# A change to a kernel

A Trainium2 kernel in raw Bass. Each change is traced through the code before it is run; then its result is given, and at the end why.

## The inputs

From the reference program:

~~~python
kernel_name = 'mk_xattn_ffn_d1_seqx_r4_3c2c3c'
~~~

The reference program's inputs, by name, type and shape:

~~~text
x: float32 [16, 256, 256]
ctx_1024: float32 [16, 256, 256]
L0_xattn_ifgate_w: float32 [16, 768]
L0_xattn_ifgate_b: float32 [16]
L0_xattn_outnorm_w: float32 [256]
L0_ffn_w1_w: float32 [1024, 256]
L0_ffn_w1_s: float32 [1024]
L0_ffn_w2_w: float32 [1024, 256]
L0_ffn_w2_s: float32 [1024]
L0_ffn_h1_w: float32 [1024, 1024]
L0_ffn_h1_s: float32 [1024]
L0_ffn_h2_w: float32 [1024, 1024]
L0_ffn_h2_s: float32 [1024]
L0_ffn_w3_w: float32 [256, 1024]
L0_ffn_w3_s: float32 [256]
~~~

## The kernel

This version passes the check below. Parts that the changes do not touch are left out, as marked.

~~~python
from contextlib import ExitStack
import numpy as np
import concourse.bass as bass
from concourse import mybir
ALU = mybir.AluOpType
ACT = mybir.ActivationFunctionType
AX = mybir.AxisListType
F32 = mybir.dt.float32
F32R = mybir.dt.float32r
BF16 = mybir.dt.bfloat16
I32 = mybir.dt.int32
P = 128
BATCH, SEQ, DIM = 16, 256, 256
HEADS, DH = 8, 32
HID = 1024
TILES = SEQ // P
CH = DIM // P
KH = HID // P
ROWGRP = P // DH
DV = DH + 1
# ... lines 21 to 23 left out
SCORE_SCALE = float(1.0 / np.sqrt(DH))
# ... lines 25 to 27 left out
W = 2
PAIRS = BATCH // W
NT = W * SEQ
Q = W * TILES
BH = W * HEADS
UNIT = 1024
N_W1 = CH * HID // UNIT
UNIT_W1, UNIT_W2 = 0, N_W1
UNIT_H1 = 2 * N_W1
UNIT_H2 = UNIT_H1 + KH
UNIT_W3 = UNIT_H2 + KH
UNITS = UNIT_W3 + KH * DIM // UNIT
COLS = UNITS * UNIT
LOADS = ((0, 2), (0, 2), (1, 2), (1, 2), (1, 1), (1, 3), (2, 4), (2, 4), (3, 2))
LAYERS = 4
GELU = 4
STAGE = 4
RAW = 4
ROW_G, ROW_FLOOR, ROW_CHUNK = 0, 32, 64
# ... lines 47 to 53 stand in the diff
GATE_STEPS = 3
SCAN_STEPS = 6
RESIDUAL_STEPS = 3
MASK_STEPS = W * CH
EXP_STEPS = W * CH
SMAT_STEPS = W * ROWGRP
def build(nc, x, x_t, ctx_tok, ctx_t, gate_w, gate_b, outnorm_w, w_cols, scales, w3_s, out):
    with ExitStack() as stack:
        def sb(name, shape, dt=F32):
            return stack.enter_context(nc.sbuf_tensor(name, shape, dt))
        def sem(name):
            return stack.enter_context(nc.semaphore(name))
        x1_kept = nc.dram_tensor("x1_kept", [PAIRS, P, CH, NT], F32, kind="Internal").ap()
        z2_kept = nc.dram_tensor("z2_kept", [PAIRS, P, CH, NT], F32, kind="Internal").ap()
# ... lines 68 to 70 left out
        wgt = sb("wgt", [P, COLS], F32R)
        h_hi = [sb(f"h_hi{n}", [P, KH, NT], F32R) for n in range(2)]
        h_lo = [sb(f"h_lo{n}", [P, KH, NT], F32R) for n in range(2)]
        z2_hi, z2_lo = h_hi[1][:, 0:CH], h_lo[1][:, 0:CH]
        decay = sb("decay", [P, BH * SEQ])
        stage = decay
        h_sq = decay[:, 0:Q * DIM]
        work = sb("work", [P, GELU, NT])
        xs = [sb(f"xs{n}", [P, Q, DIM]) for n in range(2)]
        z = sb("z", [P, Q, DIM])
        zT_buf = sb("zT", [P, CH, NT])
        ctxT_buf = sb("ctxT", [P, CH, NT])
        v_aug = sb("v_aug", [P, Q, HEADS, DV])
        rows = sb("rows", [ROWS, SEQ])
        state = sb("state", [P, W * HEADS * DV])
        num = sb("num", [P, Q * HEADS * DV])
        cols = sb("cols", [P, TILES, ROWS])
        e_cols = sb("e_cols", [P, TILES, 2, BH])
        floor = sb("floor", [P, W, TILES, HEADS])
        k_wt = num[:, 0:W * HEADS * DH].rearrange("p (b h d) -> p b h d", b=W, d=DH)
        heads = num[:].rearrange("p (n e) -> p n e", e=DV)
        gw_in = num[:, 512:512 + 3 * CH * 2 * HEADS].rearrange("p (c g) -> p c g", g=2 * HEADS)
        z2 = num[:, 0:Q * DIM].rearrange("p (q d) -> p q d", q=Q)
        z2_turned = num[:, 0:Q * DIM].rearrange("p (c n) -> p c n", c=CH)
        w3s = sb("w3s", [P, CH])
        gw_wide = sb("gw_wide", [P, 2 * CH * 2 * ROW_FLOOR])
        ident_half = num[:, 672:672 + P // 2].bitcast(BF16)
        future_half = num[:, 736:736 + P // 2].bitcast(BF16)
        gw_plain = gw_wide[:].rearrange("p (c g) -> p c g", g=2 * ROW_FLOOR)
# ... lines 100 to 106 stand in the diff
        gb_in = sb("gb_in", [GATE_COLS, 1])
        gb = sb("gb", [GATE_COLS, 1])
        stats = sb("stats", [P, Q, 6])
        mv = sb("mv", [P, Q, 2])
        minus_mean = sb("minus_mean", [P, Q])
        moments = [sb(f"moments{n}", [P, 2, Q]) for n in range(2)]
        nw = sb("nw", [P, 4, Q])
        rms = sb("rms", [P, 4, Q * HEADS])
        den = sb("den", [P, 2, Q * HEADS])
        inexact = sb("inexact", [P, UNITS])
        inexact_sum = sb("inexact_sum", [P, 1])
        general = sb("general", [1, 1], I32)
        ones = sb("ones", [P, 1])
        ps_f = stack.enter_context(nc.psum_tensor("ps_f", [P, 4, NT], F32))
        ps_a = stack.enter_context(nc.psum_tensor("ps_a", [P, 4, NT], F32))
# ... lines 122 to 154 left out
        s_near_first = sem("s_near_first")
# ... lines 156 to 160 left out
        s_ident = sem("s_ident")
# ... lines 162 to 203 left out
        s_state = sem("s_state")
        s_pv = sem("s_pv")
        s_farmm = sem("s_farmm")
        s_far = sem("s_far")
# ... lines 208 to 216 left out
        s_norm2 = sem("s_norm2")
        s_z2 = sem("s_z2")
        s_z2T = sem("s_z2T")
        s_z2hi = sem("s_z2hi")
        s_z2lo = sem("s_z2lo")
        s_a = sem("s_a")
        s_ab = sem("s_ab")
        s_silu = sem("s_silu")
        s_hf = sem("s_hf")
        s_hi1 = sem("s_hi1")
        s_lo1 = sem("s_lo1")
        s_mm = sem("s_mm")
        s_gelu = sem("s_gelu")
# ... lines 230 to 236 stand in the diff
        s_tail_y = sem("s_tail_y")
        s_tail_out = [sem(f"s_tail_out{n}") for n in range(CH)]
        def first(j):
            return isinstance(j, int) and j == 0
        def zT(j):
            return work[:, 0:CH] if first(j) else zT_buf[:]
        def ctxT(j):
            return work[:, CH:2 * CH] if first(j) else ctxT_buf[:]
        def moment_spread(k):
            per_token = z[:].rearrange("p q d -> p (q d)").rearrange("p (k t q) -> p k q t", k=2, q=Q)[:, k]
            return per_token.rearrange("p (o q) t -> p o q t", o=1).to_broadcast([P, CH, Q, P])
        def by_tile(a):
            return a.rearrange("p c (q t) -> p c q t", q=Q)
        def plain(j):
            return j < W
        gate_strips = decay[:, Q * DIM:Q * DIM + P]
        f_row = state[0:BH, 0:SEQ]
# ... lines 254 to 259 stand in the diff
        mixed = z[:].rearrange("p q d -> p (q d)")
        keys_part = zT_buf[0:GATE_COLS, 0, 0:SEQ]
        CENTRED = (2, 3)
        def gate_of(j):
            return ps_a[:, 3, 0:SEQ] if isinstance(j, int) and j == 1 else gate_out
        def x1_first(q):
            return ps_f[:, q, 0:DIM]
        def x_landed(j):
            return s_xin[j % 2], 16 * (j // 2 + j % 2)
        def spread_out(h):
            return ps_f[:, h // 2, h % 2 * SEQ:(h % 2 + 1) * SEQ]
        def score_out(j, b, rowgrp):
            return ps_f[:, rowgrp] if first(j) and b else ps_a[:, rowgrp]
        def value_out(j, b, t):
            if first(j):
                return (ps_f if b else ps_a)[:, 2 + t, 0:HEADS * DV]
            return ps_a[:, 2 + b, 0:HEADS * DV]
# ... lines 277 to 285 left out
        def score_tiles(b):
            return decay[:, b * HEADS * SEQ:(b + 1) * HEADS * SEQ].rearrange("p (c r n) -> p c r n", c=CH, r=ROWGRP)
        def decay_of(b, h, t):
            at = ((b * HEADS + h) * TILES + t) * P
            return decay[:, at:at + P]
        ORDER = [u for n in range(N_W1) for u in (UNIT_W1 + n, UNIT_W2 + n)] + list(range(UNIT_H1, UNITS))
        PER_SLOT = [len(range(n, UNITS, STAGE)) for n in range(STAGE)]
        def weights_in(eng, layer):
            eng.wait_ge(s_wgt[layer], 16 * sum(n == layer for n, _ in LOADS))
# ... lines 295 to 310 left out
        def _(sp):
# ... lines 312 to 318 left out
            def spread_moments(n, turn):
# ... lines 320 to 326 left out
                sp.dma_start(z[:].rearrange("p q d -> p (q d)"),
                             rows_out.rearrange("(o k) p q -> o (k p q)", o=1).to_broadcast([P, 2 * NT])).then_inc(s_moments_in[n], 16)
            def load_xT(j):
                sp.wait_ge(s_farmm, j)
                sp.dma_start(zT(j), x_t[j]).then_inc(s_xT, 16)
# ... lines 332 to 341 left out
            def sort_gates(j):
# ... lines 343 to 350 left out
                by_head = gate_rows.rearrange("(b t y) n -> b y t n", b=W, t=TILES)
                for k, r0 in enumerate((ROW_G, ROW_FLOOR)):
                    for b in range(W):
                        at = slice(r0 + b * HEADS, r0 + (b + 1) * HEADS)
                        sp.dma_start(gates_in[at].rearrange("h (t n) -> h t n", t=TILES), by_head[b, k * HEADS:(k + 1) * HEADS])\
# ... lines 356 to 361 left out
            def spread_max(j):
# ... lines 363 to 368 left out
                for b in range(W):
                    part = slice(b * HEADS, (b + 1) * HEADS)
                    sp.dma_start(decay[:, b * HEADS * SEQ:(b + 1) * HEADS * SEQ].rearrange("p (h t) -> p h t", h=HEADS),
                                 m_rows[part].rearrange("(o h) t -> o h t", o=1).to_broadcast([P, HEADS, SEQ]))\
# ... lines 373 to 376 left out
            def keep_z2(j):
                if first(j):
# ... lines 379 to 385 left out
            def store_last(i):
                left = slice(0, SEQ)
# ... lines 388 to 391 left out
                right = slice(SEQ, NT)
# ... lines 393 to 400 left out
            sp.dma_start(xs[0][:, 0:TILES], x[0][:, 0:TILES]).then_inc(s_x_first[0], 16)
# ... lines 402 to 407 left out
            sp.dma_start(gain_b[:], outnorm_w.to_broadcast([P, DIM])).then_inc(s_gain, 16)
# ... lines 409 to 451 left out
            def general_path(i):
                g = PAIRS + i
                sp.wait_ge(s_out, 16 * g)
                sp.sem_inc(s_alone, 1)
                sp.dma_start(resident_turned(0), x1_kept[bass.ds(i, 1)].rearrange("b p c n -> (b p) c n")).then_inc(s_x1in, 16)
                sp.sem_inc(s_alone, 1)
                sp.dma_start(z2_turned, z2_kept[bass.ds(i, 1)].rearrange("b p c n -> (b p) c n")).then_inc(s_z2in, 16)
                for q, u in enumerate(ORDER):
# ... lines 460 to 465 left out
                    sp.sem_inc(s_alone, 1)
# ... lines 467 to 469 left out
                sp.sem_inc(s_alone, 1)
                sp.dma_start(out[bass.ds(i, 1)].rearrange("b p c n -> (b p) c n"), resident_turned(0)).then_inc(s_out, 16)
                sp.wait_ge(s_out, 16 * g + 16)
                sp.sem_inc(s_alone, 1)
            if_general(sp, general_path, flag)
        @block.gpsimd
        def _(pool):
            pool.memset(gb_in[:], 0.0).then_inc(s_gb0, 1)
            def load_weights(loads):
                for n in loads:
                    layer, units = LOADS[n]
                    start = sum(u for _, u in LOADS[:n]) * UNIT
                    part = slice(start, start + units * UNIT)
# ... lines 483 to 496 left out
            def weigh_keys(j):
# ... lines 498 to 500 left out
                reuse(pool, s_z2kept, 16 * j)
                for b in range(W):
                    w = e_cols[:, 0, 1, b * HEADS:(b + 1) * HEADS].rearrange("p (h o) -> p h o", o=1).to_broadcast([P, HEADS, DH])
                    last = pool.tensor_tensor(k_wt[:, b], v_aug[:, b * TILES, :, 0:DH], w, ALU.mult)
                last.then_inc(s_kwt, 1)
            def first_gain():
                pool.wait_ge(s_gain, 17)
                pool.wait_ge(s_qk, W)
                gain = gain_b[:].rearrange("p (h d) -> p h d", d=DH)
                for q, ready in enumerate((s_near_first, s_num_first, s_near, s_num)):
                    if q == TILES:
                        pool.wait_ge(s_floored, 1)
                    pool.wait_ge(ready, 1)
                    src = heads.rearrange("p (q h) e -> p q h e", q=Q)[:, q, :, 0:DH]
# ... lines 515 to 536 stand in the diff
            weigh_keys(0)
            load_weights((4,))
            place_sorted_gate_weights()
            pool.wait_ge(s_gain, 16)
            pool.tensor_scalar(gain_b[:], gain_b[:], 1.0, None, ALU.add).then_inc(s_gain, 1)
            first_gain()
            load_weights((5, 6, 7, 8))
            for j in range(1, PAIRS):
                weigh_keys(j)
            def general_path(i):
                pool.sem_inc(s_alone, 1)
            if_general(pool, general_path)
        @block.scalar
        def _(act):
            def take_zT(j):
                source = ps_a[:, 0:CH]
                if first(j):
                    act.wait_ge(s_zT_first, 1)
                    act.activation(zT(j)[:, 0], source[:, 0], ACT.Copy).then_inc(s_zTe_first, 1)
                    act.wait_ge(s_zT, 1)
                    act.activation(zT(j)[:, 1], source[:, 1], ACT.Copy).then_inc(s_zTe, 1)
                    return
                act.wait_ge(s_zT, j + 1)
                act.activation(zT(j), source, ACT.Copy).then_inc(s_zTe, 1)
# ... lines 561 to 584 left out
            def decay_cols(j):
                act.wait_ge(s_cols, j + 1)
                reuse(act, s_num, j)
                for k, r0 in enumerate((ROW_FLOOR, ROW_CHUNK)):
                    last = act.activation(e_cols[:, :, k, :], cols[:, :, r0:r0 + BH], ACT.Exp)
                last.then_inc(s_ecols, 1)
            def decays(j, b):
                for n in range(CH * b, CH * (b + 1)):
                    act.wait_ge(s_mask, MASK_STEPS * j + n + 1)
                    part = decay[:, n * ROWGRP * SEQ:(n + 1) * ROWGRP * SEQ]
                    act.activation(part, part, ACT.Exp, scale=-1.0).then_inc(s_exp, 1)
            def first_decays(c):
                act.wait_ge(s_mask, 2 * c + 2)
                part = decay[:, c * ROWGRP * SEQ:(c + 1) * ROWGRP * SEQ]
                act.activation(part, part, ACT.Exp, scale=-1.0).then_inc(s_exp, 1)
            def masked_decays(bank):
                act.wait_ge(s_spread, HEADS // 2 + bank + 1)
                for h in (2 * bank, 2 * bank + 1):
                    for t in range(TILES):
# ... lines 604 to 608 left out
            def first_near(b, done):
                act.wait_ge(s_pv, TILES * (b + 1))
                near = value_out(0, b, 0)
                act.activation(num[:].rearrange("p (b t e) -> p b t e", b=W, t=TILES)[:, b, 0], near, ACT.Copy).then_inc(done, 1)
                squares = h_sq.rearrange("p (b t h d) -> p b t h d", b=W, t=TILES, h=HEADS)[:, b, 0]
                act.activation(squares, near.rearrange("p (h e) -> p h e", e=DV)[:, :, 0:DH], ACT.Square).then_inc(s_square, 1)
            def first_num_square():
                act.wait_ge(s_num, 1)
                squares = h_sq.rearrange("p (b t h d) -> p b t h d", b=W, t=TILES, h=HEADS)[:, :, 1]
                both = heads.rearrange("p (b t h) e -> p b t h e", b=W, t=TILES)[:, :, 1, :, 0:DH]
                act.activation(squares, both, ACT.Square).then_inc(s_square, 1)
            def take_near(j):
                dst = num[:].rearrange("p (b t e) -> p b t e", b=W, t=TILES)[:, :, 0]
                act.wait_ge(s_pv, Q * j + W)
                act.activation(dst, ps_a[:, 2:4, 0:HEADS * DV], ACT.Copy).then_inc(s_near, 1)
# ... lines 624 to 640 left out
            def take_z2(j):
                if first(j):
                    act.wait_ge(s_z2T_first, 1)
                    act.activation(z2_hi[:, 0], ps_a[:, 0], ACT.Copy).then_inc(s_z2hi_first, 1)
                    act.wait_ge(s_z2T, 1)
                    act.activation(z2_hi[:, 1], ps_a[:, 1], ACT.Copy).then_inc(s_z2hi, 1)
# ... lines 647 to 652 left out
            def copy_first_z2():
                act.activation(z2_turned, ps_a[:, 0:CH], ACT.Copy).then_inc(s_z2_taken, 1)
            def take_x1T(j):
                act.wait_ge(s_x1turn, j + 1)
                if not first(j):
                    act.wait_ge(s_norm2, NORM_STEPS * (j - 1) + 1)
                act.activation(resident_turned(j), ps_a[:, 0:CH], ACT.Copy).then_inc(s_x1T, 1)
# ... lines 660 to 677 left out
            def batch(i, a_stage, g_stage):
                j, g = i + 1, i + 2
                for m in range(KH):
# ... lines 681 to 683 left out
                    if first(i) and m == 1:
                        copy_first_z2()
                    if first(i) and m == 3:
# ... lines 687 to 689 left out
                if a_stage:
# ... lines 691 to 693 left out
                for m in range(KH):
                    gelu(i, 0, m)
                    if a_stage and m == 5:
                        take_near(j)
                for m in range(KH):
# ... lines 699 to 704 left out
                    if a_stage and m == 4:
# ... lines 706 to 708 left out
                if a_stage:
                    take_z2(j)
            act.dma_start(xs[0][:, TILES:Q], x[0][:, TILES:Q]).then_inc(s_x_first[1], 16)
# ... lines 712 to 750 left out
        def _(dve):
# ... lines 752 to 756 left out
            def rsqrt(chain, base, tile, n):
                v, half, prod, y = (tile[:, k, 0:n] for k in range(4))
                link(chain, base, dve.tensor_scalar(half.bitcast(I32), v.bitcast(I32), 1, None, ALU.logical_shift_right))
                link(chain, base, dve.tensor_scalar(y.bitcast(I32), half.bitcast(I32), -1.0, float(RSQRT_SEED), ALU.mult, ALU.add))
                for _ in range(3):
                    link(chain, base, dve.tensor_tensor(prod, y, y, ALU.mult))
                    link(chain, base, dve.scalar_tensor_tensor(prod, prod, -0.5, v, ALU.mult, ALU.mult))
                    link(chain, base, dve.scalar_tensor_tensor(y, prod, 1.5, y, ALU.add, ALU.mult))
            def newton(tile, n, done=None):
                v, half, prod, y = (tile[:, k, 0:n] for k in range(4))
                link(s_lead, 0, dve.tensor_tensor(prod, y, y, ALU.mult))
                link(s_lead, 0, dve.scalar_tensor_tensor(prod, prod, -0.5, v, ALU.mult, ALU.mult))
                refined = dve.scalar_tensor_tensor(y, prod, 1.5, y, ALU.add, ALU.mult)
# ... lines 770 to 774 left out
            def first_norm_stats(src):
                for q in range(Q):
                    dve.wait_ge(s_x_first[q // TILES], 16)
# ... lines 778 to 783 left out
            def first_norm_apply(root, src, dst, done):
                dve.wait_ge(s_root, root + 1)
                newton(nw, Q)
                for q in range(Q):
                    dve.tensor_scalar(dst[:, q], src[:, q], mv[:, q, 0:1], nw[:, 3, q:q + 1], ALU.subtract, ALU.mult).then_inc(done, 1)
                dve.wait_ge(done, Q)
            def norm_stats(chain, j, src):
# ... lines 791 to 795 left out
                if not isinstance(j, int):
                    dve.sem_inc(s_alone, 1)
# ... lines 798 to 804 left out
            def norm_apply(j, src, dst, done):
                for q in range(Q):
                    last = dve.tensor_scalar(dst[:, q], src[:, q], mv[:, q, 0:1], nw[:, 3, q:q + 1], ALU.subtract, ALU.mult)
# ... lines 808 to 823 left out
            def norm_in_place(j):
                dve.wait_ge(s_moments_in[0], 16 * (j - W) + 16)
                dve.wait_ge(s_xT, 16 * (j - W) + 16)
                dve.tensor_tensor(by_tile(zT(j)), by_tile(zT(j)), moment_spread(0), ALU.subtract).then_inc(s_xT_centred, 1)
                dve.wait_ge(s_xT_centred, j - W + 1)
                dve.tensor_tensor(by_tile(zT(j)), by_tile(zT(j)), moment_spread(1), ALU.mult).then_inc(s_zTe, 1)
            def norm_2_stats(j, src):
                norm_stats(s_norm2, j, src)
            def norm_2_turned(j):
# ... lines 833 to 836 left out
                dve.tensor_tensor(by_tile(z2_turned), by_tile(z2_turned), moment_spread(1), ALU.mult).then_inc(s_z2, 1)
# ... lines 838 to 842 left out
            def shift_g(j):
# ... lines 844 to 847 left out
                dve.scalar_tensor_tensor(g, g, CAP, f, ALU.mult, ALU.add).then_inc(s_scan, 1)
# ... lines 849 to 859 left out
            def offsets(j):
# ... lines 861 to 865 left out
                dve.tensor_scalar(rows[ROW_CHUNK:ROWS, P:SEQ], m[:, P:SEQ], -1.0, c, ALU.mult, ALU.add).then_inc(s_scan, 1)
            def first_masks():
                dve.wait_ge(s_cols, 1)
                for h in range(HEADS):
                    dve.wait_ge(s_spread, h // 2 + 1)
                    for t in range(TILES):
# ... lines 872 to 876 left out
            def masks(j):
                dve.wait_ge(s_cols, j + 1)
                for b in range(W):
                    dve.wait_ge(s_mall[b], 16 * j)
                    for c in range(CH):
                        for h in range(c * ROWGRP, (c + 1) * ROWGRP):
                            for t in range(TILES):
# ... lines 884 to 887 left out
                        last.then_inc(s_mask, 1)
            def floors(j):
                dve.wait_ge(s_ecols, j + 1)
                e = e_cols[:, :, 0, :].rearrange("p t (b h) -> p b t h", b=W)
                for b in range(W):
                    last = dve.tensor_scalar(floor[:, b], e[:, b], BACKEND_EPS, None, ALU.add)
                last.then_inc(s_floor, 1)
            def weigh_scores(j, b):
                for r in FIRST_WEIGHED if first(j) else range(ROWGRP):
                    dve.wait_ge(s_qk, W * j + b + 1)
                    dve.wait_ge(s_exp, EXP_STEPS * j + CH * (b + 1))
                    s = score_tiles(b)[:, :, r]
                    dve.scalar_tensor_tensor(s, score_out(j, b, r).rearrange("p (c n) -> p c n", c=CH), SCORE_SCALE, s, ALU.mult, ALU.mult)\
# ... lines 901 to 916 stand in the diff
                dst = num[:].rearrange("p (b t e) -> p b t e", b=W, t=TILES)[:, :, 1]
                dve.tensor_tensor(dst, ps_a[:, 2:4, 0:HEADS * DV], state[:].rearrange("p (b n) -> p b n", b=W), ALU.add)\
                   .then_inc(s_num, 1)
            def first_num(b):
                if b == 0:
                    dve.wait_ge(s_gw_whole, 2)
                dve.wait_ge(s_far, 1)
                dve.wait_ge(s_pv, TILES * (b + 1))
                dst = num[:].rearrange("p (b t e) -> p b t e", b=W, t=TILES)[:, b, 1]
                far = state[:].rearrange("p (b n) -> p b n", b=W)[:, b]
                dve.tensor_tensor(dst, value_out(0, b, 1), far, ALU.add).then_inc(s_num if b else s_num_first, 1)
                dve.wait_ge(s_num if b else s_num_first, 1)
            def first_reduce(t):
                dve.wait_ge(s_square, W + t)
                squares = h_sq.rearrange("p (b t h d) -> p b t h d", b=W, t=TILES, h=HEADS)[:, :, t]
                sums = rms[:, 2].rearrange("p (b t h) -> p b t h", b=W, t=TILES)[:, :, t]
                link(s_lead, 0, dve.tensor_reduce(sums, squares, AX.X, ALU.add))
            def first_residual():
                dve.wait_ge(s_zT, 2)
                for q in range(Q):
                    at = slice(q * HEADS, (q + 1) * HEADS)
                    per_head = den[:, 0, at].rearrange("p (h o) -> p h o", o=1).to_broadcast([P, HEADS, DH])
                    dve.wait_ge(s_gained, q + 1)
                    dve.tensor_tensor(mixed.rearrange("p (n d) -> p n d", d=DH)[:, at], gained.rearrange("p (n d) -> p n d", d=DH)[:, at],
                                      per_head, ALU.mult).then_inc(s_mixed, 1)
            def keep_first_x1(half):
                dve.wait_ge(s_mixed, Q)
                dve.wait_ge(s_x1, Q)
                at = slice(half * TILES, (half + 1) * TILES)
                dve.tensor_tensor(xs[0][:, at], z[:, at], xs[0][:, at], ALU.add).then_inc(s_resid, 1 + half)
            def first_norm_2_stats():
# ... lines 948 to 955 left out
                dve.tensor_scalar(minus_mean[:], mv[:, :, 0], -1.0, None, ALU.mult).then_inc(s_mean, 1)
            def first_norm_2_apply():
                dve.wait_ge(s_root, 3)
                newton(nw, Q, s_norm_root)
                for q in range(Q):
                    if q not in CENTRED:
                        dve.tensor_scalar(z2[:, q], x1_first(q), mv[:, q, 0:1], nw[:, 3, q:q + 1], ALU.subtract, ALU.mult).then_inc(s_z2_first, 1)
            def first_divide():
                total = heads[:, :, DH]
                dve.wait_ge(s_near, 1)
                dve.wait_ge(s_floor, 1)
                link(s_lead, 0, dve.scalar_tensor_tensor(den[:, 0], total, -1.0, total, ALU.mult, ALU.max))
# ... lines 968 to 971 left out
            def first_mix():
                link(s_lead, 0, dve.tensor_tensor(rms[:, 2], rms[:, 2], den[:, 1], ALU.mult))
                link(s_lead, 0, dve.scalar_tensor_tensor(rms[:, 2], rms[:, 2], 1.0 / DH, den[:, 1], ALU.mult, ALU.mult))
# ... lines 975 to 977 left out
                link(s_lead, 0, dve.tensor_tensor(den[:, 0], rms[:, 3], den[:, 1], ALU.mult))
            def mix_divide(j):
                count[s_mix] = 0
                base = MIX_STEPS * (j - 1)
                total = heads[:, :, DH]
# ... lines 983 to 985 left out
                link(s_mix, base, dve.scalar_tensor_tensor(den[:, 0], total, -1.0, total, ALU.mult, ALU.max))
# ... lines 987 to 989 left out
            def mix_square(j):
                base = MIX_STEPS * (j - 1)
                sq = h_sq.rearrange("p (n d) -> p n d", d=DH)
                link(s_mix, base, dve.tensor_tensor(sq, heads[:, :, 0:DH], heads[:, :, 0:DH], ALU.mult))
                link(s_mix, base, dve.tensor_reduce(rms[:, 2], sq, AX.X, ALU.add))
                link(s_mix, base, dve.tensor_tensor(rms[:, 2], rms[:, 2], den[:, 1], ALU.mult))
                link(s_mix, base, dve.scalar_tensor_tensor(rms[:, 2], rms[:, 2], 1.0 / DH, den[:, 1], ALU.mult, ALU.mult))
                link(s_mix, base, dve.tensor_scalar(rms[:, 0], rms[:, 2], RMS_EPS, None, ALU.add))
            def mix_rsqrt(j):
                base = MIX_STEPS * (j - 1)
                rsqrt(s_mix, base, rms, Q * HEADS)
                link(s_mix, base, dve.tensor_tensor(den[:, 0], rms[:, 3], den[:, 1], ALU.mult))
                assert count[s_mix] == MIX_STEPS
            def residual(j):
                n = RESIDUAL_STEPS * j
                h = heads[:, :, 0:DH]
                per_head = den[:, 0].rearrange("p (h o) -> p h o", o=1).to_broadcast([P, Q * HEADS, DH])
                dve.tensor_tensor(h, h, per_head, ALU.mult).then_inc(s_resid, 1)
                dve.wait_ge(s_resid, n + 1)
                split = h.rearrange("p (q h) d -> p q h d", q=Q)
                gain = gain_b[:].rearrange("p (o h d) -> p o h d", o=1, d=DH).to_broadcast([P, Q, HEADS, DH])
                dve.tensor_tensor(split, split, gain, ALU.mult).then_inc(s_resid, 1)
                dve.wait_ge(s_resid, n + 2)
                dve.wait_ge(*x_landed(j))
                kept = xs[j % 2][:].rearrange("p q (h d) -> p (q h) d", d=DH)
                dve.tensor_tensor(kept, h, kept, ALU.add).then_inc(s_resid, 1)
                dve.wait_ge(s_resid, n + 3)
            def take_z2(j):
                if first(j):
                    dve.wait_ge(s_z2hi_first, 1)
                    dve.tensor_tensor(z2_lo[:, 0], ps_a[:, 0], z2_hi[:, 0].bitcast(F32), ALU.subtract).then_inc(s_z2lo_first, 1)
                    dve.wait_ge(s_z2hi, 1)
                    dve.tensor_tensor(z2_lo[:, 1], ps_a[:, 1], z2_hi[:, 1].bitcast(F32), ALU.subtract).then_inc(s_z2lo, 1)
# ... lines 1023 to 1025 left out
            def swiglu(i, m):
# ... lines 1027 to 1032 left out
                dve.scalar_tensor_tensor(work[:, 2 + m % 2], ps_f[:, bank], scl[:, 1, m:m + 1], work[:, m % 2],
                                         ALU.mult, ALU.mult).then_inc(s_hf, 1)
# ... lines 1035 to 1041 left out
            def finish(i):
                kept = resident_turned(i)
                if first(i):
# ... lines 1045 to 1049 left out
                for c in range(CH):
                    dve.wait_ge(s_ymm, CH * i + c + 1)
                    dve.scalar_tensor_tensor(kept[:, c], ps_f[:, (turn_of(i) + c) % 4], w3s[:, c:c + 1], kept[:, c],
                                             ALU.mult, ALU.add).then_inc(s_y, 1)
            def decide():
                dve.wait_ge(s_inexact_all, 1)
                dve.tensor_scalar(general[:], ps_a[0:1, 0, 0:1], 0.0, None, ALU.is_gt).then_inc(s_general, 1)
            def finish_last(i):
                kept = resident_turned(i)
                dve.wait_ge(s_x1kept, 16 * i + 16)
                for n, (ready, count, c, at, done) in enumerate(((s_ymm, CH * i + 1, 0, slice(0, NT), s_y),
                                                                 (s_tail_ymm, 1, 1, slice(0, SEQ), s_tail_y),
                                                                 (s_ymm, CH * i + 2, 1, slice(SEQ, NT), s_y))):
# ... lines 1063 to 1065 left out
                    dve.scalar_tensor_tensor(kept[:, c, at], ps_f[:, (turn_of(i) + n) % 4, at], w3s[:, c:c + 1], kept[:, c, at],
                                             ALU.mult, ALU.add).then_inc(done, 1)
            def compare(n):
# ... lines 1069 to 1074 left out
                dve.scalar_tensor_tensor(marks(n), raw(n), 1.0, wgt[:, n * UNIT:(n + 1) * UNIT].bitcast(F32),
                                         ALU.mult, ALU.not_equal, accum_out=inexact[:, n:n + 1]).then_inc(s_inexact, 1)
# ... lines 1077 to 1083 left out
            def batch(i, a_stage, g_stage, last=False):
                j, g = i + 1, i + 2
                for m in range(KH):
                    swiglu(i, m)
                    if first(i) and m < W:
# ... lines 1089 to 1092 left out
                if a_stage:
# ... lines 1094 to 1096 left out
                for m in range(KH):
                    lo(i, 0, m)
                    if a_stage and m == 1:
# ... lines 1100 to 1105 left out
                    if a_stage and m == 5:
                        take_state(j)
                    if a_stage and m == 6:
# ... lines 1109 to 1111 left out
                    if a_stage and m == 7:
# ... lines 1113 to 1116 left out
                if a_stage:
# ... lines 1118 to 1123 left out
                for m in range(KH):
                    lo(i, 1, m)
                    if a_stage and m == 5:
# ... lines 1127 to 1136 left out
                if a_stage:
                    take_z2(j)
                if last:
                    finish_last(i)
                else:
                    finish(i)
            dve.memset(rows[:], 0.0).then_inc(s_cleared, 1)
            dve.memset(state[:, 0:2 * SEQ], 0.0).then_inc(s_cleared, 1)
            first_norm_stats(xs[0])
            first_norm_apply(0, xs[0], z, s_z_first)
            dve.wait_ge(s_const, 16)
            dve.tensor_scalar(gb[:], gb_in[:], 1.0 / CAP, None, ALU.mult).then_inc(s_gb, 1)
            norm_1_stats(1)
            norm_rsqrt(s_norm1, 1)
            norm_1_apply(1)
# ... lines 1152 to 1158 stand in the diff
            take_state(0)
            weigh_scores(0, 1)
            take_far(0)
            first_num(0)
            first_num(1)
            first_divide()
            first_reduce(0)
            first_reduce(1)
            first_mix()
            first_residual()
            first_norm_2_stats()
            scan_f(1)
            first_norm_2_apply()
# ... lines 1172 to 1184 left out
        def _(pe):
# ... lines 1186 to 1190 left out
            def turn_z(j):
# ... lines 1192 to 1194 left out
                else:
                    pe.wait_ge(s_far, j)
                turn(z, ps_a[:, 0:CH], s_zT)
            def turn_first(src, ready, half_done, done):
                for q in range(Q):
                    pe.wait_ge(ready, q + 1)
                    for c in range(CH):
                        last = pe.transpose(ps_a[:, c, q * P:(q + 1) * P], src[:, q, c * P:(c + 1) * P], ident[:])
                        if q == Q - 1:
                            last.then_inc(done if c else half_done, 1)
            def turn_x1(j):
                pe.wait_ge(s_resid, RESIDUAL_STEPS * (j + 1))
                if first(j):
                    pe.wait_ge(s_z2_taken, 1)
                    pe.wait_ge(s_z2lo, 1)
                turn(resident(j), ps_a[:, 0:CH], s_x1turn)
            def plain_gates(j, source, base):
                to = gate_of(j)[0:GATE_COLS]
                for c in range(CH):
                    if first(j) and base == 0:
                        pe.wait_ge(s_zTe if c else s_zTe_first, 1)
                    for b in range(W):
                        at = slice(HEADS * (1 - b), HEADS * (1 - b) + GATE_COLS)
                        last = pe.matmul(to, gw_plain[:, base + c, at], source[:, c, b * SEQ:(b + 1) * SEQ],
                                         start=(base == CH and b == 0 and c == 0), stop=(base == 0 and b == W - 1 and c == CH - 1))
                return last
            def plain_gates_keys(j):
                pe.wait_ge(s_gw_plain, 3)
                pe.wait_ge(s_ctxT[j], 16)
                if j:
                    to = gate_of(1)[0:GATE_COLS]
                    for c in range(CH):
                        for b in range(W):
                            at = slice(HEADS * (1 - b), HEADS * (1 - b) + GATE_COLS)
                            last = pe.matmul(to, gw_plain[:, CH + c, at], ctxT(j)[:, c, b * SEQ:(b + 1) * SEQ],
# ... lines 1230 to 1233 left out
            def plain_gates_normed(j):
                if not first(j):
                    pe.wait_ge(s_zTe, j + 1)
                plain_gates(j, zT(j), 0).then_inc(s_gate, 1)
# ... lines 1238 to 1250 left out
            def first_turn_z2():
                for q in (0, 2, 1, 3):
# ... lines 1253 to 1256 left out
                    for c in range(CH):
                        last = pe.transpose(ps_a[:, c, q * P:(q + 1) * P], z2[:, q, c * P:(c + 1) * P], ident[:])
                        if q == Q - 1:
                            last.then_inc(s_z2T if c else s_z2T_first, 1)
            def spread_maxima(b, h0):
                for h in (h0, h0 + 1):
                    row = b * HEADS + h
                    last = pe.matmul(spread_out(h), ident[:, row:row + 1].to_broadcast([P, P]), state[:, SEQ:2 * SEQ],
                                     start=True, stop=b == 0)
                    if b:
                        later = future_half.rearrange("p (o n) -> p o n", o=1).to_broadcast([P, TILES, P])
                        last = pe.matmul(spread_out(h).rearrange("p (o n) -> p o n", o=TILES), ident_half, later,
                                         start=False, stop=True)
                last.then_inc(s_spread, 1)
            def gates(j):
# ... lines 1272 to 1275 left out
                for base, source in ((CH, ctxT(j)), (0, zT(j))):
                    for c in range(CH):
                        for n in range(STRIPS):
                            strip = slice(n * STRIP, (n + 1) * STRIP)
                            last = pe.matmul(strips_out[strip], gw[:, base + c], source[:, c, n * P:(n + 1) * P],
                                             start=(base == CH and c == 0), stop=(base == 0 and c == CH - 1))
                last.then_inc(s_gate, 1)
            def turn_rows(j):
                pe.wait_ge(s_scan, SCAN_STEPS * j + SCAN_STEPS)
                for t in range(TILES):
                    last = pe.transpose(rows_out[:, t * ROWS:(t + 1) * ROWS], rows[:, t * P:(t + 1) * P], ident[0:ROWS, 0:ROWS])
                last.then_inc(s_colT, 1)
            def scores(j, b):
# ... lines 1289 to 1294 left out
                elif first(j):
                    pe.wait_ge(s_exp, EXP_STEPS)
                else:
                    pe.wait_ge(s_smat, SMAT_STEPS * j + ROWGRP)
                for t in range(TILES):
                    for c in range(CH):
                        for r in range(ROWGRP):
                            d = slice(r * DH, (r + 1) * DH)
                            col = (c * TILES + t) * P
                            at = slice((b * TILES + t) * P, (b * TILES + t + 1) * P)
                            last = pe.matmul(score_out(j, b, r)[:, col:col + P], ctxT(j)[d, c, at], zT(j)[d, c, at], start=True, stop=True)
                last.then_inc(s_qk, 1)
            def make_state(j):
                pe.wait_ge(s_kwt, j + 1)
                pe.wait_ge(s_smat, SMAT_STEPS * j + (ROWGRP if first(j) else SMAT_STEPS))
                for b in range(W):
                    for h in range(HEADS):
                        strip = slice(h % ROWGRP * DH, (h % ROWGRP + 1) * DH)
                        last = pe.matmul(ps_a[strip, b, h * DV:(h + 1) * DV], k_wt[:, b, h, :],
                                         v_aug[:, b * TILES, h, :], start=True, stop=True)
                last.then_inc(s_st, 1)
            def values_of_head(j, b, h, t):
                for n in range(STRIPS):
                    strip = slice(n * STRIP, (n + 1) * STRIP)
                    last = pe.matmul(value_out(j, b, t)[strip, h * DV:(h + 1) * DV], decay_of(b, h, t)[:, strip],
                                     v_aug[:, b * TILES + t, h, :], start=True, stop=True)
                return last
            def first_values(b, part):
                pe.wait_ge(s_smat, ROWGRP * b + 2 * part + 2)
                for r in FIRST_WEIGHED[2 * part:2 * part + 2]:
                    for h in (r, r + ROWGRP):
                        for t in range(TILES):
                            if (b, part) == (0, 1):
                                for n in range(W):
                                    strip = slice(n * P // W, (n + 1) * P // W)
                                    last = pe.matmul(value_out(0, b, t)[strip, h * DV:(h + 1) * DV], decay_of(b, h, t)[:, strip],
                                                     v_aug[:, b * TILES + t, h, :], start=True, stop=True)
                            else:
                                last = values_of_head(0, b, h, t)
                last.then_inc(s_pv, 1)
            def values(j, t, b):
                if t == 1:
                    pe.wait_ge(s_near, j + 1)
                for h in range(HEADS):
                    last = values_of_head(j, b, h, t)
                last.then_inc(s_pv, 1)
            def read_state(j):
                pe.wait_ge(s_state, j + 1)
# ... lines 1343 to 1351 stand in the diff
                    slot = ORDER.index(u) % STAGE
                    return stage[:, slot * UNIT + col:slot * UNIT + col + width]
                return wgt[:, u * UNIT + col:u * UNIT + col + width]
            def moving(a, as_is):
                return a.bitcast(F32) if as_is else a
            def swiglu(i, m, as_is):
                bank = (turn_of(i) + 2 * m) % 4
                if m == 1:
                    reuse(pe, s_y, W * i)
                if m >= 2:
                    pe.wait_ge(s_hf, KH * i + m - 1)
                per = KH // N_W1
                for half, base in enumerate((UNIT_W1, UNIT_W2)):
                    if as_is and m % per == 0:
# ... lines 1366 to 1415 left out
            def count_inexact():
                pe.wait_ge(s_inexact_sum, 1)
                pe.matmul(ps_a[0:1, 0, 0:1], inexact_sum[:], ones[:], start=True, stop=True).then_inc(s_inexact_all, 1)
            def project(i, as_is, final):
                per = UNIT // DIM
                def part(c, n, at, ks):
                    for k in ks:
# ... lines 1423 to 1426 left out
                        to = ps_f[:, (turn_of(i) + n) % 4, at]
                        pe.matmul(to, w, moving(h_hi[0][:, k, at], as_is), start=(k == 0), stop=False)
                        last = pe.matmul(to, w, moving(h_lo[0][:, k, at], as_is), start=False, stop=(k == KH - 1))
                    return last
                whole, left, right = slice(0, NT), slice(0, SEQ), slice(SEQ, NT)
# ... lines 1432 to 1443 left out
            def batch(i, a_stage, g_stage, as_is=False, last=False):
                j, g = i + 1, i + 2
                if as_is:
                    pe.wait_ge(s_y, W * i)
                weights_in(pe, 0)
                if not first(i):
                    pe.wait_ge(s_z2lo, i + 1)
                if first(i):
                    first_swiglu()
                for m in range(1 if first(i) else 0, KH):
                    swiglu(i, m, as_is)
                    if first(i) and m == 2:
                        turn_rows(1)
                    if first(i) and m == 3:
# ... lines 1458 to 1469 stand in the diff
                        make_state(j)
# ... lines 1471 to 1477 stand in the diff
                        turn_x1(j)
                    if g_stage and m == 7:
                        turn_rows(g)
                def within_2(m):
                    if a_stage and m == 7:
                        read_state(j)
                        values(j, 1, 0)
                        values(j, 1, 1)
                def between_2(k):
                    pass
                def between_3(k):
                    pass
                def within_3(m):
                    pass
                weights_in(pe, 1)
                hidden_layer(i, 0, as_is, between_2, within_2, after_2)
                weights_in(pe, 2)
                hidden_layer(i, 1, as_is, between_3, within_3, after_3)
                weights_in(pe, 3)
                project(i, as_is, last)
            def keep_clock(products, bank):
                for _ in range(products):
                    pe.matmul(bank[:, 0:P], ident[:], ident[:], start=True, stop=True)
            def keep_clock_wide(products, bank):
# ... lines 1502 to 1508 stand in the diff
            turn_first(z, s_z_first, s_zT_first, s_zT)
            keep_clock(2, ps_f[:, 3])
            plain_gates_normed(0)
            plain_gates_keys(1)
            keep_clock_wide(2, ps_f[:, 3])
            keep_clock(2, ps_f[:, 3])
            pe.wait_ge(s_scan, 3)
            pe.wait_ge(s_cleared, 2)
            spread_maxima(0, 0)
            turn_rows(0)
            for h in (2, 4, 6):
                spread_maxima(0, h)
            pe.wait_ge(s_half_const, 2)
# ... lines 1522 to 1531 left out
            read_state(0)
# ... lines 1533 to 1539 left out
            keep_clock(10, ps_a[:, 2])
            pe.wait_ge(s_zTe, 2)
            first_turn_z2()
            keep_clock(2, ps_a[:, 2])
# ... lines 1544 to 1548 left out
def kernel(x, ctx_1024, L0_xattn_ifgate_w, L0_xattn_ifgate_b, L0_xattn_outnorm_w, L0_ffn_w1_w, L0_ffn_w1_s, L0_ffn_w2_w,
# ... lines 1550 to 1555 left out
    v_aug = np.ones((PAIRS, P, Q, HEADS, DV), np.float32)
    v_aug[..., 0:DH] = tok(ctx).reshape(PAIRS, P, Q, HEADS, DH)
# ... lines 1558 to 1587 left out
~~~

## The check

Each version is built for the chip and then run in the instruction-level simulator with its race detector on. The run must end, and the outputs must be finite and agree with the reference within bounds. A version can fail by a data race, a semaphore race, a deadlock, NaN or inf, wrong values, a read of memory that it has not written, or a refusal by the build. The simulator fills memory that was never written with NaN and refuses most reads of bytes that still belong to an earlier tile. The race detector takes semaphore waits and drains, with what follows from them, as order. Queue order serves between TensorE's matmuls and transposes, except in the row-tile case below; on another engine it does not order a compute instruction's write after an earlier compute instruction's read, whatever the distance. It also counts as data races, when nothing orders them, two engines on one PSUM bank and 32-partition quadrant, reads included; two matmuls from different row tiles of one tiling mode into one bank and quadrant; and two Pool instructions in which different Q7 cores both read or both write the same 16 partitions, the cores being counted from each operand's start partition. A wait on an engine's compute instruction covers its earlier compute instructions. Most reads of SBUF or PSUM bytes last written under another tensor's name are refused, padding included.

## Change 1, to the kernel above

~~~diff
--- before.py
+++ after.py
@@ -47,7 +47,6 @@
 ROWS = ROW_CHUNK + BH
 GATE_COLS = ROW_FLOOR + BH
 COMPARED = (2, 1, 2, 1, 2, 1, 2, 1, 2, 1, 2, 1, 2, 1, 1, 0)
-EVEN_PER_BLOCK, EVEN_MORE = 1, 1
 RSQRT_STEPS = 11
 NORM_STEPS = 3 + RSQRT_STEPS
 MIX_STEPS = 8 + RSQRT_STEPS + 1
@@ -100,7 +99,6 @@
         gain_b = sb("gain_b", [P, DIM])
         ident = sb("ident", [P, P])
         future = sb("future", [P, P])
-        head_mask = sb("head_mask", [P, CH, ROWGRP, DV])
         gw = sb("gw", [P, 2 * CH, STRIP])
         gates_in = sb("gates_in", [GATE_COLS, SEQ])
         scl = sb("scl", [P, 4, KH])
@@ -230,7 +228,6 @@
         s_hi = sem("s_hi")
         s_lo = sem("s_lo")
         s_ymm = sem("s_ymm")
-        s_even = sem("s_even")
         s_y = sem("s_y")
         s_out = sem("s_out")
         s_tail_ymm = sem("s_tail_ymm")
@@ -254,6 +251,7 @@
         m_row = state[0:BH, SEQ:2 * SEQ]
         gate_out = ps_a[:, 2, 0:SEQ]
         strips_out = ps_a[:, 2, 0:P]
+        far_out = ps_a[:, :, HEADS * DV:HEADS * DV + W * CH * DV].rearrange("p r (x d) -> p r x d", d=DV)
         rows_out = ps_a[:, 2, SEQ:SEQ + TILES * ROWS]
         FIRST_WEIGHED = (2, 3, 0, 1)
         gained = work[:, CH:2 * CH].rearrange("p c n -> p (c n)")
@@ -515,22 +513,16 @@
                     dst = gained.rearrange("p (q h d) -> p q h d", q=Q, h=HEADS)[:, q]
                     pool.tensor_tensor(dst, src, gain, ALU.mult).then_inc(s_gained, 1)
             pool.memset(ident[:], 0.0).then_inc(s_ident, 1)
-            pool.memset(head_mask[:], SCORE_SCALE).then_inc(s_ident, 1)
             pool.memset(future[:], 0.0).then_inc(s_ident, 1)
             pool.memset(ones[:], 1.0).then_inc(s_ident, 1)
             pool.memset(gw_plain, 0.0).then_inc(s_gw_plain, 1)
-            pool.wait_ge(s_ident, 4)
+            pool.wait_ge(s_ident, 3)
             pool.affine_select(out=ident[:], in_=ident[:], compare_op=ALU.not_equal, fill=1.0, base=0,
                                pattern=[[-1, P]], channel_multiplier=1).then_inc(s_ident, 1)
             pool.affine_select(out=future[:], in_=future[:], compare_op=ALU.is_ge, fill=MASKED, base=0,
                                pattern=[[1, P]], channel_multiplier=-1).then_inc(s_ident, 1)
-            pool.affine_select(out=head_mask[:], in_=head_mask[:], compare_op=ALU.is_ge, fill=0.0, base=0,
-                               pattern=[[0, CH], [-DH, ROWGRP], [0, DV]], channel_multiplier=1).then_inc(s_ident, 1)
-            pool.wait_ge(s_ident, 7)
-            pool.affine_select(out=head_mask[:], in_=head_mask[:], compare_op=ALU.is_ge, fill=0.0, base=DH - 1,
-                               pattern=[[0, CH], [DH, ROWGRP], [0, DV]], channel_multiplier=-1).then_inc(s_ident, 1)
             place_gate_weights()
-            pool.wait_ge(s_ident, 6)
+            pool.wait_ge(s_ident, 5)
             pool.tensor_copy(ident_half, ident[:]).then_inc(s_half_const, 1)
             pool.tensor_copy(future_half, future[:]).then_inc(s_half_const, 1)
             load_weights((0, 1, 2, 3))
@@ -901,16 +893,13 @@
                        .then_inc(s_smat, 1)
             def take_state(j):
                 dve.wait_ge(s_st, j + 1)
-                mask = head_mask[:].rearrange("p c h d -> p (c h d)").rearrange("p (o n) -> p o n", o=1)\
-                    .to_broadcast([P, W, HEADS * DV])
-                dve.tensor_tensor(state[:].rearrange("p (b n) -> p b n", b=W), ps_a[:, 0:W, 0:HEADS * DV], mask, ALU.mult)\
+                dve.tensor_scalar(state[:].rearrange("p (b n) -> p b n", b=W), ps_a[:, 0:W, 0:HEADS * DV], SCORE_SCALE, None, ALU.mult)\
                    .then_inc(s_state, 1)
             def take_far(j):
                 dve.wait_ge(s_farmm, j + 1)
-                far = state[:].rearrange("p (b h d) -> p b h d", b=W, d=DV)
-                u = e_cols[:, 1, 1, :].rearrange("p (b h o) -> p b h o", b=W, o=1).to_broadcast([P, W, HEADS, DV])
-                dve.tensor_tensor(far, ps_a[:, 0:W, 0:HEADS * DV].rearrange("p b (h d) -> p b h d", d=DV), u, ALU.mult)\
-                   .then_inc(s_far, 1)
+                far = state[:].rearrange("p (x r d) -> p r x d", r=ROWGRP, d=DV)
+                u = e_cols[:, 1, 1, :].rearrange("p (x r o) -> p r x o", r=ROWGRP, o=1).to_broadcast([P, ROWGRP, W * CH, DV])
+                dve.tensor_tensor(far, far_out, u, ALU.mult).then_inc(s_far, 1)
             def take_num(j):
                 dve.wait_ge(s_far, j + 1)
                 dve.wait_ge(s_pv, Q * j + Q)
@@ -1152,7 +1141,7 @@
             scan_f(0)
             shift_g(0)
             scan_m(0)
-            dve.wait_ge(s_ident, 8)
+            dve.wait_ge(s_ident, 5)
             first_masks()
             floors(0)
             weigh_scores(0, 0)
@@ -1343,9 +1332,11 @@
                 for b in range(W):
                     at = slice((b * TILES + 1) * P, (b * TILES + 2) * P)
                     for c in range(CH):
-                        n = ROWGRP * DV
-                        last = pe.matmul(ps_a[:, b, c * n:(c + 1) * n], zT(j)[:, c, at],
-                                         state[:, (b * CH + c) * n:(b * CH + c + 1) * n], start=True, stop=True)
+                        for r in range(ROWGRP):
+                            d = slice(r * DH, (r + 1) * DH)
+                            h = (b * CH + c) * ROWGRP + r
+                            last = pe.matmul(far_out[:, r, b * CH + c], zT(j)[d, c, at], state[d, h * DV:(h + 1) * DV],
+                                             start=True, stop=True)
                 last.then_inc(s_farmm, 1)
             def columns(u, col, width, as_is):
                 if as_is:
@@ -1458,12 +1449,7 @@
                         turn_x1(0)
                     if a_stage and m == 4:
                         scores(j, 0)
-                def even_out(n):
-                    if a_stage:
-                        for _ in range(EVEN_PER_BLOCK + (n < EVEN_MORE)):
-                            pe.sem_inc(s_even, 1)
                 def after_2(m):
-                    even_out(m)
                     if a_stage and m == 3:
                         scores(j, 1)
                     if a_stage and m == 5:
@@ -1471,7 +1457,6 @@
                         values(j, 0, 0)
                         values(j, 0, 1)
                 def after_3(m):
-                    even_out(KH + m)
                     if g_stage and m == 2:
                         gates(g)
                     if a_stage and m == 4:
@@ -1502,7 +1487,7 @@
                 moving_in = ident[:].rearrange("p (o n) -> p o n", o=1).to_broadcast([P, NT // P, P])
                 for _ in range(products):
                     pe.matmul(bank.rearrange("p (o n) -> p o n", o=NT // P), ident[:], moving_in, start=True, stop=True)
-            pe.wait_ge(s_ident, 5)
+            pe.wait_ge(s_ident, 4)
             keep_clock_wide(2, ps_f[:, 3])
             keep_clock(2, ps_f[:, 3])
             plain_gates_keys(0)
~~~

### Trace

1. Hunks in order.
- `EVEN_PER_BLOCK, EVEN_MORE` removed.
- SBUF tensor `head_mask` removed.
- Semaphore `s_even` removed.
- New view `far_out`: `ps_a` banks 0 to 3, columns 264 to 396, shape [128, 4, 4, 33].
- Pool prologue: one memset and two `affine_select` on `head_mask` removed; `s_ident` waits 4→3 and 6→5; the wait for 7 removed.
- `take_state`: the mask product becomes `tensor_scalar` by `SCORE_SCALE`. `take_far` reads `far_out` (four banks) with new views of `state` and `e_cols`.
- DVE wait `s_ident` 8→5.
- `read_state`: 4 full matmuls become 16 matmuls with K=32 into `far_out`.
- `even_out` and its two calls removed.
- PE wait `s_ident` 5→4.

2. `s_ident` counts. After the change the memsets of `ident`, `future`, `ones` give 3, the select on `ident` gives 4, the select on `future` gives 5. Pool waits for 3 before the selects and 5 before the copies. PE waits for 4, which is `ident` finished, as 5 was before (4 memsets + 1). DVE waits for 5, the total. All increments come from Pool instructions; every wait can be met. `s_even` had increments only in the printed lines, and the diff removes no wait on it.

3. Unwritten memory in `take_state`? It reads `ps_a[:, 0:W, 0:264]` over all partitions. `make_state` writes only strip `h % 4` for head h's 33 columns. The rest holds older contents; the old product read the same bytes, and NaN times a zero mask would have been NaN, so they are finite. `turn_first` writes banks 0 and 1 whole for j=0. Now those leftovers enter `state` scaled instead of zeroed.

4. Do the leftovers reach a result? `read_state` reads `state[d, h*DV:(h+1)*DV]` with `h = (b*CH + c)*ROWGRP + r`, `d` = partitions 32r to 32r+32. For b=0,c=0,r=0: head 0, strip 0. For b=0,c=1,r=2: h=6, local head 6, 6 % 4 = 2, strip 2. For b=1,c=1,r=3: h=15, columns 495 to 528, local head 7, strip 3. Only the strips `make_state` wrote are read. `take_far` then overwrites all of `state`. `zT(j)[d, c, at]` holds dimensions c·128 + 32r, which is head 4c + r. Values agree.

5. Layout of `take_far`. `state` as `(x r d)` with x = b·2 + c gives column (x·4 + r)·33 = h·33, the old `(b h d)` order. `e_cols[:, 1, 1, :]` as `(x r o)` gives index x·4 + r = b·8 + head. `far_out[:, r, x]` is bank r, columns 264 + 33x; the last ends at 396, below 512. One PSUM input, three free dims, fp32 aligned: legal.

6. Row tiles. Row tile r writes bank r only, so different row tiles never share a bank within `read_state`. Both operands start at partition 32r, 96 included, a position the Trainium skill (TensorE: Matmul & The Clock Gate) allows. Each matmul has `start=True, stop=True`; the Trainium skill (PSUM — Partial Sum Buffer) states that such a start clears bits over the bank, not data, so neighbouring results stay. `last.then_inc(s_farmm, 1)` sits on the last matmul, and matmuls complete in program order. The neighbours `values` and `first_values` use all 128 rows, a different tiling mode.

7. New footprint: PE now writes banks 2 and 3 in `read_state`, and DVE now reads them in `take_far`. The check counts two engines on one bank and quadrant as a race even at disjoint columns. Each other user of banks 2 and 3 needs an order.

8. Steady state, j ≥ 1, PE after `read_state`. In `within_2` at m == 7: `read_state(j)`, `values(j, 1, 0)`, `values(j, 1, 1)`. `values` with t == 1 waits only `pe.wait_ge(s_near, j + 1)`, then writes `value_out(j, b, 1)` = `ps_a[:, 2 + b, 0:264]`, over all strips. For j=1: bank 2, then bank 3. Meanwhile `take_far(1)` waits `dve.wait_ge(s_farmm, 2)` and reads columns 264 to 396 of banks 0 to 3 on all 128 partitions.

9. Is either side ordered? DVE read after the PE writes would need a wait on `s_pv` for `Q*j + Q`. That wait stands in `take_num`, after `dve.wait_ge(s_far, j + 1)`, so after `take_far`. `take_far` itself has only the `s_farmm` wait, whose increment precedes `values(j, 1, ·)` in PE order. The body of `lo`, the one DVE call between `take_state(j)` at m == 5 and `take_far(j)` at m == 6, is left out; the diff adds no wait there, and before the change `take_far` read banks 0 and 1 only, so needed none. PE writes after the DVE read would need a wait on `s_far`. `values` has none; `s_near` comes from ACT's `take_near(j)`, which waits `s_pv` at `Q*j + W` and follows nothing of `take_far(j)`. The printed PE wait on `s_far` is in `turn_z`. So the PE write of banks 2 and 3 and the DVE read of the same banks and quadrants are unordered.

10. Steady state, before `read_state`. ACT's `take_near(j)` reads `ps_a[:, 2:4, 0:264]`. `read_state(j)` waits only `pe.wait_ge(s_state, j + 1)`; the wait on `s_near` comes one call later. Does `take_state(j)` follow `take_near(j)`? On ACT it is called after `gelu(i, 0, 5)`. DVE runs `take_state(j)` after `lo(i, 0, 5)`, which at most depends on that gelu, issued before `take_near`. The bodies of `lo` and `hidden_layer` are left out, so a wait there for gelu 6 or 7 cannot be excluded. From the printed lines this is a second possible race, ACT read against PE write, on banks 2 and 3.

11. First pass, j=0. `value_out(0, 0, t)` is `ps_a[:, 2 + t, 0:264]`, written by `first_values(0, ·)` and read by ACT in `first_near(0)` (bank 2) after `s_pv` 2. `take_far(0)` reads banks 2 and 3 after `s_farmm` 1 with no wait on `s_near_first`. `read_state(0)` waits `s_state` 1 only. The PE lines around `read_state(0)` are left out, so the order of `first_near(0)` against the new write and read is not settled; it is possibly an earlier instance of the same conflict.

12. Written before read: all 16 blocks of `far_out` are written on 128 partitions before `s_farmm`. `gate_out` (bank 2, 0 to 256) does not overlap in bytes, which does not settle its order on bank 2; `rows_out` (bank 2, 256 to 416) overlaps in bytes, but `turn_rows(g)` runs at `after_3` m == 7, behind `turn_x1(j)`, which waits `s_resid` from DVE instructions after `take_far(j)`. That closes the overlap of this `turn_rows(g)` with `take_far(j)`.

13. Weighing. Counts, shapes and values hold, and the build has no reason to refuse. The conflict of steps 8 and 9 is present on every schedule for j=1 onward: nothing printed orders `values(j, 1, b)` against `take_far(j)` on banks 2 and 3. Steps 10 and 11 may trigger earlier and are of the same kind. The forecast is a PSUM bank data race.

Verdict before the run: it fails with a data race (chance of passing: 5 in 100).

### Result

The version failed with a data race.

~~~text
PsumBankConflict: PSUM bank conflict (core 0): Activation READ(ps_a) and the earlier PE WRITE(ps_a) both use PSUM bank 6, partitions 0-31, and nothing orders them: the earlier instruction is PE instruction #163 and engine Activation is only synchronized with PE instructions through #152.
Prior Instruction I-4852 :  PE Matmult out=[dt.float32@ps_a_set+1354:[[2048, 128], [1, 33]]] in=[dt.float32@state_set+34122:[[528, 32], [1, 33]], dt.float32@work_set+131456:[[2048, 32], [1, 128]]] start_tensor_calc=True stop_tensor_calc=True tile_size=(32, 128) tile_position=(64, 0) 
Current Instruction I-723 : ACT Activation wait:S[s_pv]>=2 out=[dt.float32@num_set:[[1056, 128], [1, 264]]] in=[dt.float32@ps_a_set+1024:[[2048, 128], [1, 264]], 0, 1, 0] func=ActivationFunctionType.Copy  update:S[s_near_first]++1
~~~

## Trying a fix

Step 11 found it: `first_near(0)` reads bank 6 (`ps_a` bank 2) after `s_pv` 2, while PE #163 of `read_state(0)` writes it. Returning `far_out` to banks 0 and 1, with semaphore order between row tiles, cures this and steps 8 to 10 without cross-engine waits that could deadlock.

~~~diff
--- before.py
+++ after.py
@@ -203,4 +203,5 @@
         s_pv = sem("s_pv")
         s_farmm = sem("s_farmm")
+        s_far_tile = sem("s_far_tile")
         s_far = sem("s_far")
         s_near = sem("s_near")
@@ -252,5 +253,5 @@
         gate_out = ps_a[:, 2, 0:SEQ]
         strips_out = ps_a[:, 2, 0:P]
-        far_out = ps_a[:, :, HEADS * DV:HEADS * DV + W * CH * DV].rearrange("p r (x d) -> p r x d", d=DV)
+        far_out = ps_a[:, 0:W, 0:HEADS * DV].rearrange("p b (h d) -> p b h d", d=DV)
         rows_out = ps_a[:, 2, SEQ:SEQ + TILES * ROWS]
         FIRST_WEIGHED = (2, 3, 0, 1)
@@ -898,6 +899,6 @@
             def take_far(j):
                 dve.wait_ge(s_farmm, j + 1)
-                far = state[:].rearrange("p (x r d) -> p r x d", r=ROWGRP, d=DV)
-                u = e_cols[:, 1, 1, :].rearrange("p (x r o) -> p r x o", r=ROWGRP, o=1).to_broadcast([P, ROWGRP, W * CH, DV])
+                far = state[:].rearrange("p (b h d) -> p b h d", b=W, d=DV)
+                u = e_cols[:, 1, 1, :].rearrange("p (b h o) -> p b h o", b=W, o=1).to_broadcast([P, W, HEADS, DV])
                 dve.tensor_tensor(far, far_out, u, ALU.mult).then_inc(s_far, 1)
             def take_num(j):
@@ -1330,12 +1331,16 @@
             def read_state(j):
                 pe.wait_ge(s_state, j + 1)
-                for b in range(W):
-                    at = slice((b * TILES + 1) * P, (b * TILES + 2) * P)
-                    for c in range(CH):
-                        for r in range(ROWGRP):
-                            d = slice(r * DH, (r + 1) * DH)
+                for r in range(ROWGRP):
+                    if r:
+                        pe.wait_ge(s_far_tile, (ROWGRP - 1) * j + r)
+                    d = slice(r * DH, (r + 1) * DH)
+                    for b in range(W):
+                        at = slice((b * TILES + 1) * P, (b * TILES + 2) * P)
+                        for c in range(CH):
                             h = (b * CH + c) * ROWGRP + r
-                            last = pe.matmul(far_out[:, r, b * CH + c], zT(j)[d, c, at], state[d, h * DV:(h + 1) * DV],
+                            last = pe.matmul(far_out[:, b, c * ROWGRP + r], zT(j)[d, c, at], state[d, h * DV:(h + 1) * DV],
                                              start=True, stop=True)
+                    if r < ROWGRP - 1:
+                        last.then_inc(s_far_tile, 1)
                 last.then_inc(s_farmm, 1)
             def columns(u, col, width, as_is):
~~~

`read_state` and `take_far` now touch only banks 0 and 1, the footprint before the change, so ACT and `values` keep banks 2 and 3. Each row tile starts after the previous one completed; three increments per `j` match `(ROWGRP - 1) * j + r`, and PE waits only on its own earlier matmuls. One semaphore replaces `s_even`. A remaining risk is a second fault hidden behind the first, perhaps leftovers in `take_state`, or a left-out use. Chance of passing: 86 in 100.

The patched version passed the check.

The pass confirms that the reported conflict is gone and that no second fault follows in the simulator; the patched version was not run on a chip. The patch cures the fault and keeps the K=32 matmuls without `head_mask`. It gives up the four-bank layout, and with it the overlap of different row tiles: three waits on `s_far_tile` stand in each `read_state`. That waits for `s_near` or `s_far` "could deadlock" rests on left-out lines and was not tried.

## Why change 1 failed

The rule is in both the check and the Trainium skill (PSUM — Partial Sum Buffer): two engines may not touch one bank and quadrant unordered, even at disjoint columns. Before the change `read_state` wrote banks 0 and 1 only, so separate banks protected `first_near`.

By the skill page a chip would be harmed whenever the two accesses overlap in time: `PSUM_COLLISION`, status 1004, mostly wrong reads (not run).

The trace in hindsight. The kind of fault was right, but the verdict rested on a different pair than the one reported. Step 7 found the new footprint on banks 2 and 3. Step 11 named the reported pair and left it open because the PE lines were left out; the message settles it as unordered. Steps 9 and 10 also rested partly on left-out lines, and step 13's "every schedule" inherits that. Their races for j ≥ 1 were not shown, since the failing run stopped at j=0. The patched version has neither, because `read_state` writes and `take_far` reads only banks 0 and 1.

To carry over. When a change spreads a matmul's output over further PSUM banks, list every other engine's access to those banks in the quadrants written, in the special first pass as well as in the steady loop, and find what orders each one. Disjoint columns in one bank and quadrant give no protection.
